# A change to a kernel

A Trainium2 kernel in Tile for eight cores. Each change is traced through the code before it is run; then its result is given, and at the end why.

## The inputs

From the reference program:

~~~python
kernel_name = 'mk_vit_tower_d1_tok_img768_r4_1944f4'
~~~

The reference program's inputs, by name, type and shape, before any split over the cores:

~~~text
x: bfloat16 [32, 3, 96, 96]
L0_tok_ln1_g: bfloat16 [768]
L0_tok_ln1_b: bfloat16 [768]
L0_tok_Wl: bfloat16 [768, 192]
L0_tok_bl: bfloat16 [192]
L0_tok_ln2_g: bfloat16 [192]
L0_tok_ln2_b: bfloat16 [192]
L0_attn_W_qkv: bfloat16 [192, 576]
L0_attn_b_qkv: bfloat16 [576]
L0_attn_W_out: bfloat16 [192, 192]
L0_attn_b_out: bfloat16 [192]
L0_ffn_w_router: bfloat16 [192, 8]
L0_ffn_wi: bfloat16 [8, 192, 768]
L0_ffn_wo: bfloat16 [8, 768, 192]
~~~

## The kernel

This version passes the check below.

~~~python
import ml_dtypes
import numpy as np
from concourse import mybir
from concourse.libnrt import PhysicalAddress, get_dma_mask_from_physical, logical_to_physical_core_id
BF = mybir.dt.bfloat16
F32 = mybir.dt.float32
ACT = mybir.ActivationFunctionType
ALU = mybir.AluOpType
AX = mybir.AxisListType
EPS = 1e-5
NEG = -30000.0
def input_shard_spec():
    return {"x": (("core_a", "core_b", "hbm"), None, None, None)}
class Consts:
    def __init__(self):
        self.cols, self.at, self.n = [], {}, 0
    def add(self, name, a):
        full = np.zeros((128, a.shape[1]), np.float32)
        full[: a.shape[0]] = a
        self.at[name] = (self.n, a.shape[0], a.shape[1])
        self.n += a.shape[1]
        self.cols.append(full)
    def array(self):
        return np.concatenate(self.cols, axis=1)
def make_consts():
    c = Consts()
    c.add("ident", np.eye(128))
    a = np.zeros((100, 36))
    pos = np.zeros((100, 72))
    for i in range(2):
        for q in range(36):
            a[64 * i + q, q + 1 :] = NEG
            pos[64 * i + q, 36 * i + q] = 1
    c.add("aneg", a)
    c.add("aneg3", np.concatenate([np.tile(a, (1, 3)), np.zeros((100, 20))], axis=1))
    c.add("pos", pos)
    sel = np.zeros((24, 8, 128))
    for g in range(8):
        for j in range(3):
            sel[3 * g + j, g, 36 * j : 36 * j + 36] = -1
    c.add("sel", sel.reshape(24, 1024))
    o = np.zeros((108, 2, 128))
    for p in range(108):
        j = p // 36
        for par in range(2):
            o[p, par, 48 * par + 16 * j : 48 * par + 16 * j + 16] = 1
    c.add("oblk", o.reshape(108, 256))
    c.add("tri", np.triu(np.ones((72, 72))))
    c.add("trs", np.triu(np.ones((72, 72)), 1))
    c.add("ones", np.ones((128, 96)))
    c.add("iota", np.tile(np.repeat(np.arange(1, 46) - 64, 8), (72, 1)))
    c.add("mark", np.concatenate([-64 * np.eye(72), np.zeros((72, 56))], axis=1))
    return c
def kernel(tc, ins, outs):
    nc = tc.nc
    out = outs[0]
    C = make_consts()
    cdram = nc.inline_tensor(C.array().astype(ml_dtypes.bfloat16), "cbf")
    km = np.zeros((128, 3), np.float32)
    for p in range(112):
        if p % 64 < 48:
            km[p, (p % 64) // 16] = 0.25
    fdram = nc.inline_tensor(np.concatenate([np.eye(128, dtype=np.float32), km], axis=1), "cf32")
    V, A, G, T, SP = nc.vector, nc.scalar, nc.gpsimd, nc.tensor, nc.sync
    with (
        tc.sbuf_pool(name="w", bufs=1) as wp,
        tc.psum_pool(name="ps", bufs=1) as pp,
    ):
        nbank = [0]
        def bank(i, shape, dt=F32):
            nbank[0] += 1
            return pp.tile(shape, dt, tag=f"b{i}", name=f"ps{nbank[0]}")
        def sb(shape, dt, name):
            return wp.tile(shape, dt, name=name)
        E = mybir.EngineType
        region = tc.manual_schedule(engines={E.PE, E.Activation, E.DVE, E.Pool})
        region.__enter__()
        xt = sb([112, 43, 96], BF, "xt")
        wg = sb([112, 8, 194], BF, "wg")
        fil = sb([128, 512], BF, "fil")
        selt = sb([16, 80], BF, "selt")
        V.memset(selt[:], 0.0)
        V.memset(fil[:].bitcast(F32), 0.0)
        V.memset(xt[32:64, 0:24].bitcast(F32), 0.0)
        V.memset(wg[32:64].bitcast(F32), 0.0)
        def warm(b, n, cols=512):
            f = bank(b, [128, 512])
            for _ in range(n):
                T.matmul(f[:, 0:cols], fil[:, 0:128], fil[:, 0:cols], start=True, stop=True)
        x = ins["x"]
        Wl = ins["L0_tok_Wl"]
        wl = sb([48, 16, 192], BF, "wl")
        gb = sb([16, 2, 48], BF, "gb")
        wl_src = Wl[:, :].rearrange("(p k c) e -> c p k e", c=3, k=16)
        xv = x[:, :, :, :].rearrange("b c (hp p1) w -> c p1 b hp w", p1=16)
        def ldx(eng, c, b):
            eng.dma_start(out=xt[16 * c : 16 * c + 16, 6 * b : 6 * b + 6, :], in_=xv[c, :, b])
        def ldw(eng, c):
            eng.dma_start(out=wl[16 * c : 16 * c + 16], in_=wl_src[c])
        A.preload_act_table_set("natural_log_exp_and_others")
        G.dma_start(out=gb[:, 0], in_=ins["L0_tok_ln1_g"][:].rearrange("(p k) -> p k", p=16))
        G.affine_select(
            out=selt[:],
            in_=selt[:],
            compare_op=ALU.not_equal,
            fill=1.0,
            base=32,
            pattern=[[-1, 80]],
            channel_multiplier=1,
        )
        G.dma_start(out=gb[:, 1], in_=ins["L0_tok_ln1_b"][:].rearrange("(p k) -> p k", p=16))
        for c in range(3):
            ldw(SP, c)
        ldx(G, 0, 0)
        ldx(G, 1, 0)
        for c, b in ((2, 0), (2, 1), (0, 1), (2, 2), (0, 2), (0, 3), (2, 3)):
            ldx(SP, c, b)
        for c, b in ((1, 1), (1, 2), (1, 3)):
            ldx(G, c, b)
        bl = sb([1, 192], BF, "bl")
        g2 = sb([72, 192], BF, "g2")
        b2 = sb([72, 192], BF, "b2")
        G.dma_start(out=bl[:], in_=ins["L0_tok_bl"][:].rearrange("(o d) -> o d", o=1))
        cb = sb([128, C.n], BF, "cb")
        wr = sb([96, 2, 8], BF, "wr")
        cf = sb([128, 131], F32, "cf")
        wq = sb([97, 2, 576], BF, "wq")
        wo_ = sb([97, 2, 192], BF, "wout")
        SP.dma_start(out=wr[:], in_=ins["L0_ffn_w_router"][:, :].rearrange("(k p) c -> p k c", k=2))
        SP.dma_start(out=wo_[0:96], in_=ins["L0_attn_W_out"][:, :].rearrange("(k p) c -> p k c", k=2))
        SP.dma_start(out=cb[:, 0:128], in_=cdram[:, 0:128])
        SP.dma_start(out=wq[0:96], in_=ins["L0_attn_W_qkv"][:, :].rearrange("(k p) c -> p k c", k=2))
        SP.dma_start(out=cb[:, 128:], in_=cdram[:, 128:])
        SP.dma_start(out=cf[:], in_=fdram[:, :])
        G.dma_start(out=g2[:], in_=ins["L0_tok_ln2_g"][:].partition_broadcast(72))
        G.dma_start(out=wo_[96:97, 1, :], in_=ins["L0_attn_b_out"][:].rearrange("(o d) -> o d", o=1))
        G.dma_start(out=b2[:], in_=ins["L0_tok_ln2_b"][:].partition_broadcast(72))
        G.dma_start(out=wq[96:97, 1, :], in_=ins["L0_attn_b_qkv"][:].rearrange("(o d) -> o d", o=1))
        wia = sb([128, 8, 768], BF, "wia")
        wib = sb([128, 8, 384], BF, "wib")
        wo = sb([128, 8, 2, 3, 192], BF, "wo")
        wi_src = ins["L0_ffn_wi"]
        for e in range(0, 8, 4):
            SP.dma_start(out=wia[:, e : e + 4], in_=wi_src[e : e + 4, 0:128, :].rearrange("e p f -> p e f"))
        for k in range(2):
            SP.dma_start(
                out=wib[64 * k : 64 * k + 64],
                in_=wi_src[:, 128:192, 384 * k : 384 * k + 384].rearrange("e p f -> p e f"),
            )
        for e0, e1 in ((0, 4), (4, 8)):
            SP.dma_start(
                out=wo[:, e0:e1].rearrange("p e k s d -> p (e k) (s d)"),
                in_=ins["L0_ffn_wo"][e0:e1, :, :].rearrange("e (k p s) d -> p (e k) (s d)", k=2, s=3),
            )
        def K(name):
            o, r, n = C.at[name]
            return cb[0:r, o : o + n]
        ident = K("ident")
        aneg, aneg3, pos = K("aneg"), K("aneg3"), K("pos")
        sel = K("sel").rearrange("p (g m) -> p g m", g=8)
        oblk = K("oblk").rearrange("p (a b) -> p a b", a=2)
        def wide(name):
            o = C.at[name][0]
            return cb[0:72, o : o + 128]
        tri, trs, mark, o72 = wide("tri"), wide("trs"), wide("mark"), wide("ones")
        iota = K("iota").rearrange("p (c e) -> p c e", e=8)
        identf = cf[:, 0:128]
        kmask = cf[0:128, 128:131]
        eps = sb([128, 1], F32, "eps")
        V.memset(eps[:], EPS)
        on = sb([112, 96], BF, "on")
        V.memset(on[:], 1.0)
        V.memset(wg[0:48, :, 192:193], 1.0)
        V.memset(wg[64:112, :, 192:193], 1.0)
        xnT = sb([97, 2, 144], BF, "xnT")
        aT = sb([97, 2, 256], BF, "aT")
        xz = sb([97, 2, 3, 4, 128], BF, "xz")
        vblk = [sb([108, 2, 2, 2, 128], BF, f"vblk{pr}") for pr in range(2)]
        kb = [sb([128, 4, 128], BF, f"kb{hh}") for hh in range(2)]
        wqk = sb([97, 2, 2, 2, 128], BF, "wqk")
        wkm = sb([97, 2, 512], BF, "wkm")
        eo = sb([128, 4, 192], BF, "eo")
        ht = sb([128, 8, 6, 64], BF, "ht")
        every = sb([72, 7, 2, 192], BF, "every")
        def sm(name, shape, dt=F32):
            return wp.tile(shape, dt, name=name)
        def rstd_of(name, var_ap, shape):
            ln, r = sm(name + "l", shape), sm(name + "r", shape)
            A.activation(ln[:], var_ap, ACT.Ln, bias=eps[0:72])
            A.activation(r[:], ln[:], ACT.Exp, scale=-0.5)
            return r
        A.copy(
            xz[:].rearrange("p c j i m -> p (c j i m)").bitcast(F32).rearrange("p (a b) -> p a b", b=256),
            fil[0:97].bitcast(F32).unsqueeze(1).to_broadcast([97, 6, 256]),
        )
        A.copy(
            xt[:, 24:43].rearrange("p (o r) k -> p o (r k)", o=1).bitcast(F32),
            fil[0:112, 0:32].bitcast(F32)[:, 0:1].unsqueeze(2).to_broadcast([112, 1, 912]),
        )
        V.memset(wqk[:].bitcast(F32), 0.0)
        V.memset(wkm[:].bitcast(F32), 0.0)
        warm(7, 5)
        gp = bank(0, [48, 16])
        gq = bank(4, [48, 16])
        gbk = gb[:].rearrange("p g (k c) -> p g k c", c=3)
        def spread(dst, which):
            for c in range(3):
                T.matmul(dst[:], selt[:, 32 - 16 * c : 80 - 16 * c], gbk[:, which, :, c], start=(c == 0), stop=(c == 2))
        gs = sb([48, 16], F32, "gs")
        b1s = sb([48, 16], BF, "b1s")
        spread(gp, 0)
        V.tensor_copy(gs[:], gp[:])
        warm(7, 2)
        spread(gq, 1)
        warm(7, 1)
        for k in range(8):
            if k == 2:
                V.tensor_copy(b1s[:], gq[:])
            for s in range(2):
                o = wg[64 * s : 64 * s + 48, k, 0:192]
                i, g = wl[:, 8 * s + k], gs[:, 8 * s + k : 8 * s + k + 1]
                who = "VAVVAVVVAVVAVVAV"[2 * k + s]
                if who == "V":
                    V.tensor_scalar(o, i, g, None, ALU.mult)
                else:
                    A.activation(o, i, ACT.Copy, scale=g)
        Bp, cp_ = bank(1, [72, 192]), bank(3, [72, 192])
        for k in range(16):
            T.matmul(Bp[:], b1s[:, k : k + 1].to_broadcast([48, 72]), wl[:, k], start=(k == 0), stop=False)
        for k in range(8):
            T.matmul(cp_[:], on[:, 0:72], wg[:, k, 0:192], start=(k == 0), stop=(k == 7))
        for r0, r1_ in ((0, 12), (12, 24)):
            V.tensor_copy(xt[64:112, r0:r1_, 0:88], xt[0:48, r0:r1_, 8:96])
        xw = xt[:].rearrange("p r (w k) -> p (r w) k", k=16)
        yb = [bank(i, [128, 193]) for i in (2, 6)]
        y = [b[0:72] for b in yb]
        e2b = bank(0, [128, 2])
        e2 = e2b[0:72]
        xq = [sb([112, 640], BF, f"xq{t}") for t in range(2)]
        for t in range(2):
            G.memset(xq[t][:, 576:640].bitcast(F32), 0.0)
        def sq_of(t):
            A.activation(
                xq[t][:, 0:576].rearrange("p (k w) -> p w k", k=8), xw[:, t:144:2, 0:8], ACT.Square
            )
        sq_of(0)
        woc = sb([97, 2, 192], BF, "woc")
        wnm = sb([97, 2], F32, "wnm")
        def y_of(t, ks):
            for k in ks:
                T.matmul(yb[t][:], xw[:, t:256:2, k], wg[:, k, 0:193], start=(k == 0), stop=(k == 7))
        def e2_of(t):
            for k in range(8):
                T.matmul(
                    e2b[:, t : t + 1], xq[t][:, 72 * k : 72 * k + 128], on[:, 0:1], start=(k == 0), stop=(k == 7)
                )
        def per_t(name, shape, dt=F32):
            return [sb(shape, dt, f"{name}{t}") for t in range(2)]
        nmu, msq, var = per_t("nmu", [72, 1]), per_t("msq", [72, 1]), per_t("var", [72, 1])
        z, yy, u, h, hc = (per_t(n, [72, 192]) for n in ("z", "yy", "u", "h", "hc"))
        lnt, r1, r2, r3w = per_t("lnt", [72, 3]), per_t("r1", [72, 1]), per_t("r2", [72, 1]), per_t("r3w", [72, 96], BF)
        st3, mv3 = per_t("st3", [72, 6]), per_t("mv3", [72, 2])
        def nmu_of(t):
            V.tensor_scalar(nmu[t][:], y[t][:, 192:193], -1.0 / 768, None, ALU.mult)
        def msq_of(t):
            V.scalar_tensor_tensor(msq[t][:], y[t][:, 192:193], -1.0 / 768, nmu[t][:], ALU.mult, ALU.mult)
        def mom(t):
            nmu_of(t)
            msq_of(t)
        def var_of(t):
            V.scalar_tensor_tensor(var[t][:], e2[:, t : t + 1], 1.0 / 768, msq[t][:], ALU.mult, ALU.subtract)
            A.activation(lnt[t][:, 0:1], var[t][:], ACT.Ln, bias=eps[0:72])
            A.activation(r1[t][:], lnt[t][:, 0:1], ACT.Exp, scale=-0.5)
        junk = sb([72, 192], F32, "junk")
        cs = sb([72, 192], F32, "cs")
        ys, nm, v2 = per_t("ys", [72, 1]), per_t("nm", [72, 1]), per_t("v2", [72, 1])
        def nm_of(t):
            V.tensor_scalar(nm[t][:], ys[t][:], -1.0 / 192, None, ALU.mult)
        def z_of(t):
            V.scalar_tensor_tensor(z[t][:], cs[:], nmu[t][:], y[t][:, 0:192], ALU.mult, ALU.add)
        def yy_of(t):
            V.scalar_tensor_tensor(yy[t][:], z[t][:], r1[t][:], Bp[:], ALU.mult, ALU.add, accum_out=ys[t][:])
        def ln2(t):
            A.activation(junk[:], yy[t][:], ACT.Square, bias=nm[t][:], accum_out=v2[t][:])
            A.activation(lnt[t][:, 1:2], v2[t][:], ACT.Ln, scale=1.0 / 192, bias=eps[0:72])
            A.activation(r2[t][:], lnt[t][:, 1:2], ACT.Exp, scale=-0.5)
        def u_of(t):
            V.scalar_tensor_tensor(u[t][:], yy[t][:], nm[t][:], g2[:], ALU.add, ALU.mult)
        def h_of(t):
            V.scalar_tensor_tensor(h[t][:], u[t][:], r2[t][:], b2[:], ALU.mult, ALU.add)
        def ln3(t):
            V.bn_stats(st3[t][:], h[t][:])
        def hc_of(t):
            V.tensor_scalar(hc[t][:], h[t][:], mv3[t][:, 0:1], None, ALU.subtract)
        def qk_weights(kc):
            r = 96 + kc
            src = wq[0:r, kc, 288:384].rearrange("p (a j c) -> p a j c", a=2, j=3)
            for a in range(2):
                dst = wkm[0:r, kc, 64 * a : 64 * a + 432].rearrange("p (j x) -> p j x", x=144)[:, :, 0:16]
                G.tensor_copy(dst, src[:, a])
            for qk in range(2):
                src = wq[0:r, kc, 192 * qk : 192 * qk + 192].rearrange("p (h a c) -> p h a c", h=2, a=2)
                dst = wqk[0:r, kc, qk].rearrange("p h (a c) -> p h a c", a=2)[:, :, :, 0:48]
                G.tensor_copy(dst, src)
        wrs = bank(5, [96, 8])
        woT = bank(4, [96, 2, 2, 98], BF)
        wrc = sb([96, 2, 8], F32, "wrc")
        wrp = sb([96, 2, 17], BF, "wrp")
        woTs = sb([96, 2, 2, 98], BF, "woTs")
        wrss = sb([96, 8], F32, "wrss")
        rawh = sb([8, 2, 72], F32, "rawh")
        rawp = sb([8, 2, 2, 128], BF, "rawp")
        wrf = sb([97, 2, 9], F32, "wrf")
        wrx = sb([97, 2, 17], F32, "wrx")
        wor = sb([97, 2, 2, 9], BF, "wor")
        G.memset(xnT[96:97, 1, :], 1.0)
        G.memset(wrp[:, :, 16:17], -1.0)
        y_of(0, range(8))
        e2_of(0)
        T.matmul(Bp[:], on[0:1, 0:72], bl[:], start=False, stop=True)
        y_of(1, range(8))
        A.copy(cs[:], cp_[:])
        qk_weights(0)
        qk_weights(1)
        sq_of(1)
        mom(0)
        var_of(0)
        z_of(0)
        e2_of(1)
        mom(1)
        yy_of(0)
        var_of(1)
        z_of(1)
        nm_of(0)
        ln2(0)
        u_of(0)
        yy_of(1)
        nm_of(1)
        for kc in range(2):
            T.matmul(wrs[:], on[0:96, 0:96], wr[:, kc], start=(kc == 0), stop=(kc == 1))
        for dh in range(2):
            for kc in range(2):
                r = 96 + kc
                T.transpose(woT[:, dh, kc, 0:r], wo_[0:r, kc, 96 * dh : 96 * dh + 96], ident[0:r, 0:r])
        ln2(1)
        A.copy(wrss[:], wrs[:])
        u_of(1)
        G.tensor_scalar(wrss[:], wrss[:], 1.0 / 192, None, ALU.mult)
        G.tensor_tensor(
            out=wrc[:], in0=wr[:], in1=wrss[:].unsqueeze(1).to_broadcast([96, 2, 8]), op=ALU.subtract
        )
        G.tensor_copy(wrp[:, :, 0:8], wrc[:])
        G.tensor_tensor(out=wrp[:, :, 8:16], in0=wrc[:], in1=wrp[:, :, 0:8], op=ALU.subtract)
        A.copy(woTs[:, :, 0, 0:96], woT[:, :, 0, 0:96])
        A.copy(woTs[:, :, 1, 0:97], woT[:, :, 1, 0:97])
        for hh in range(2):
            G.memset(kb[hh][:].bitcast(F32), 0.0)
        warm(7, 8)
        h_of(0)
        ln3(0)
        h_of(1)
        V.bn_aggr(mv3[0][:], st3[0][:])
        ln3(1)
        hc_of(0)
        V.bn_aggr(mv3[1][:], st3[1][:])
        hc_of(1)
        for t in range(2):
            A.activation(lnt[t][:, 2:3], mv3[t][:, 1:2], ACT.Ln, bias=eps[0:72])
            A.activation(r3w[t][:], lnt[t][:, 2:3].to_broadcast([72, 96]), ACT.Exp, scale=-0.5)
        S = [[bank(((1, 2), (7, 3))[hh][par], [100, 2, 3, 36]) for par in range(2)] for hh in range(1)]
        def s_mask(hh):
            for par in range(2):
                T.matmul(
                    S[hh][par][:].rearrange("p t j k -> p (t j) k"),
                    ident[0:100, 0:100],
                    aneg.unsqueeze(1).to_broadcast([100, 6, 36]),
                    start=True,
                    stop=True,
                )
        warm(7, 3)
        opb = [bank((5, 4)[t], [128, 488]) for t in range(2)]
        for t in range(2):
            T.matmul(opb[t][:], fil[:, 0:128], fil[:, 0:488], start=True, stop=True)
        s_mask(0)
        warm(7, 1)
        htp = [bank((0, 6)[t], [96, 2, 72]) for t in range(2)]
        r3p = bank(3, [96, 2, 72])
        hT = per_t("hT", [96, 2, 72])
        op = [o[0:72, 0:192] for o in opb]
        rhp = [o[0:8, 192:264] for o in opb]
        def op_h(t):
            T.matmul(op[t], ident[0:72, 0:72], hcp[t][:, 0], start=True, stop=False, skip_group_check=True)
            T.matmul(op[t], ident[0:72, 0:72], hcp[t][:, 1], start=False, stop=True, skip_group_check=True)
        def to_T(t):
            for kc in range(2):
                T.transpose(htp[t][:, kc], hc[t][:, 96 * kc : 96 * kc + 96], identf[0:72, 0:72])
        def to_r3(t):
            T.matmul(r3p[:, t], r3w[t][:], ident[0:72, 0:72], start=True, stop=True)
        def to_xnT(t):
            V.tensor_tensor(
                out=xnT[0:96, :, t::2],
                in0=hT[t][:],
                in1=r3p[:, t].unsqueeze(1).to_broadcast([96, 2, 72]),
                op=ALU.mult,
            )
        def raw_h(t):
            for kc in range(2):
                T.matmul(rhp[t], wrc[:, kc], hT[t][:, kc], start=(kc == 0), stop=(kc == 1))
        for t in range(2):
            to_T(t)
        for t in range(2):
            A.copy(hT[t][:], htp[t][:])
        for t in range(2):
            to_r3(t)
        hcp = per_t("hcp", [72, 2, 192], BF)
        for t in range(2):
            G.tensor_copy(hcp[t][:, 0], hc[t][:])
            G.tensor_tensor(out=hcp[t][:, 1], in0=hc[t][:], in1=hcp[t][:, 0], op=ALU.subtract)
        wrr = bank(7, [97, 2, 17])
        for kc in range(2):
            r = 96 + kc
            for dh in range(2):
                T.matmul(
                    wrr[0:r, kc], woTs[:, dh, kc, 0:r], wrp[:, dh], start=(dh == 0), stop=(dh == 1)
                )
        for t in range(2):
            to_xnT(t)
        A.copy(wrx[0:96, 0], wrr[0:96, 0])
        A.copy(wrx[0:97, 1], wrr[0:97, 1])
        raw_h(0)
        raw_h(1)
        for j in range(3):
            G.memset(xz[96:97, 1, j, :, 36 * j : 36 * j + 36], 1.0)
        for j in range(3):
            G.tensor_copy(
                xz[0:96, :, j, :, 36 * j : 36 * j + 36],
                xnT[0:96].rearrange("p c (i q) -> p c i q", i=4),
            )
        for kc in range(2):
            r = 96 + kc
            G.tensor_scalar(wnm[0:r, kc : kc + 1], wrx[0:r, kc, 16:17], 1.0 / 192, None, ALU.mult)
            G.tensor_tensor(out=wrf[0:r, kc, 0:8], in0=wrx[0:r, kc, 0:8], in1=wrx[0:r, kc, 8:16], op=ALU.add)
            G.tensor_scalar(wrf[0:r, kc, 8:9], wrx[0:r, kc, 16:17], -1.0 / 192, None, ALU.mult)
            G.tensor_copy(wor[0:r, kc, 0], wrf[0:r, kc])
            G.tensor_tensor(out=wor[0:r, kc, 1], in0=wrf[0:r, kc], in1=wor[0:r, kc, 0], op=ALU.subtract)
        qs = [sb([128, 144], BF, f"qs{hh}") for hh in range(2)]
        kp, kq = bank(7, [128, 144]), bank(6, [128, 3, 144])
        qp = [bank((3, 0)[hh], [128, 144]) for hh in range(2)]
        xnr = [xnT[0 : 96 + kc, kc] for kc in range(2)]
        def proj(dst, w):
            for kc in range(2):
                T.matmul(dst, w(kc, 96 + kc), xnr[kc], start=(kc == 0), stop=(kc == 1))
        proj(kp[:], lambda kc, r: wqk[0:r, kc, 1, 0])
        V.tensor_tensor(
            out=kb[0][:, :, 0:108].rearrange("p i (j k) -> p i j k", j=3),
            in0=kp[:].rearrange("p (i k) -> p i k", i=4).unsqueeze(2).to_broadcast([128, 4, 3, 36]),
            in1=kmask.unsqueeze(1).unsqueeze(3).to_broadcast([128, 4, 3, 36]),
            op=ALU.mult,
        )
        proj(qp[0][:], lambda kc, r: wqk[0:r, kc, 0, 0])
        A.copy(qs[0][:], qp[0][:])
        for j in range(3):
            proj(kq[:, j], lambda kc, r: wkm[0:r, kc, 128 * j : 128 * j + 128])
        A.activation(
            kb[1][:, :, 0:108].rearrange("p i (j k) -> p i j k", j=3),
            kq[:].rearrange("p j (i k) -> p i j k", i=4),
            ACT.Copy,
            scale=0.25,
        )
        for kc in range(2):
            r = 96 + kc
            A.activation(woc[0:r, kc], wo_[0:r, kc], ACT.Identity, bias=wnm[0:r, kc : kc + 1])
        proj(qp[1][:], lambda kc, r: wqk[0:r, kc, 0, 1])
        V.tensor_copy(qs[1][:], qp[1][:])
        mx = sb([100, 2, 2, 2, 3], BF, "mx")
        for t in range(2):
            A.copy(rawh[:, t], rhp[t])
        for pr in range(2):
            G.memset(vblk[pr][:].bitcast(F32), 0.0)
        for hh in range(2):
            G.memset(aT[:, hh, 144:256].bitcast(F32), 0.0)
        G.memset(aT[96:97, 1, 0:144], 1.0)
        G.memset(rawp[:].bitcast(F32), 0.0)
        G.tensor_copy(rawp[:, 0, :, 0:72], rawh[:])
        G.tensor_tensor(out=rawp[:, 1, :, 0:72], in0=rawh[:], in1=rawp[:, 0, :, 0:72], op=ALU.subtract)
        def s_of(hh):
            for im in range(4):
                for par in range(2):
                    t, i, b = im // 2, im % 2, 64 * par
                    T.matmul(
                        S[hh][par][64 * i : 64 * i + 36, t],
                        qs[hh][b : b + 48, 36 * im : 36 * im + 36],
                        kb[hh][b : b + 48, im, 0:108],
                        start=False,
                        stop=True,
                        skip_group_check=True,
                    )
            for par in range(2):
                V.tensor_reduce(mx[:, par, :, hh], S[hh][par][:], AX.X, ALU.max)
        s_of(0)
        S.append([bank((7, 3)[par], [100, 2, 3, 36]) for par in range(2)])
        s_mask(1)
        s_of(1)
        st_ = [bank((0, 6)[par], [128, 2, 4, 36]) for par in range(2)]
        for par in range(2):
            T.matmul(
                st_[par][:].rearrange("p h (t i) q -> p (h t) (i q)", t=2),
                aneg3,
                pos.unsqueeze(1).to_broadcast([100, 4, 72]),
                start=True,
                stop=True,
            )
        for hh in range(2):
            for im in range(4):
                for par in range(2):
                    b = 64 * par
                    T.matmul(
                        st_[par][:, hh, im],
                        kb[hh][b : b + 48, im],
                        qs[hh][b : b + 48, 36 * im : 36 * im + 36],
                        start=False,
                        stop=True,
                        skip_group_check=True,
                    )
        vps = [bank((1, 2)[pr], [128, 2, 4, 3, 16]) for pr in range(2)]
        def v_of(im):
            for j in range(3):
                for kc in range(2):
                    r = 96 + kc
                    T.matmul(
                        vps[im // 2][:, im % 2, :, j],
                        xz[0:r, kc, j, im],
                        wq[0:r, kc, 384:576].rearrange("p (g j d) -> p g j d", g=4, j=3)[:, :, j],
                        start=(kc == 0),
                        stop=(kc == 1),
                    )
        def v_out(pr, engs):
            for par, eng in enumerate(engs):
                base = vblk[pr][:].rearrange("p i h a c -> p (i h) (a c)")
                eng(
                    base[:, :, 176 * par : 176 * par + 48],
                    vps[pr][0:108].rearrange("p i (h a) j d -> p (i h) a (j d)", h=2)[:, :, par],
                )
        v_of(0)
        mxT = sb([24, 128], BF, "mxT")
        tp = bank(7, [24, 100], BF)
        T.transpose(tp[:], mx[:].rearrange("p a t h j -> p (a t h j)"), ident[0:100, 0:100])
        V.tensor_copy(mxT[:, 0:100], tp[:])
        v_of(1)
        v_out(0, (V.tensor_copy, V.tensor_copy))
        op_h(0)
        pT = [sb([128, 2, 4, 36], BF, f"pT{par}") for par in range(2)]
        mxi = mxT[:].rearrange("p (i q) -> p i q", i=2)[:, :, 0:36]
        for par in range(2):
            for hh in range(2):
                for t in range(2):
                    T.matmul(
                        st_[par][:, hh, 2 * t : 2 * t + 2],
                        sel[:, 4 * par + 2 * t + hh],
                        mxi,
                        start=False,
                        stop=True,
                        skip_group_check=True,
                    )
        v_of(2)
        v_of(3)
        for hh in range(2):
            for par in range(2):
                A.activation(pT[par][:, hh], st_[par][:, hh], ACT.Exp)
        v_out(1, (V.tensor_copy, V.tensor_copy))
        dn = [bank((3, 7)[hh], [128, 144]) for hh in range(2)]
        av = [bank((1, 2)[hh], [128, 144]) for hh in range(2)]
        ld, rd = per_t("ld", [96, 144]), per_t("rd", [96, 144])
        for hh in range(2):
            for par in range(2):
                T.matmul(
                    dn[hh][:],
                    oblk[:, par],
                    pT[par][0:108, hh].rearrange("p i q -> p (i q)"),
                    start=(par == 0),
                    stop=(par == 1),
                )
            A.activation(ld[hh][:], dn[hh][0:96], ACT.Ln)
        warm(6, 1)
        for hh in range(2):
            A.activation(rd[hh][:], ld[hh][:], ACT.Exp, scale=-1.0)
        for hh in range(2):
            for im in range(4):
                for par in range(2):
                    T.matmul(
                        av[hh][:, 36 * im : 36 * im + 36],
                        vblk[im // 2][:, im % 2, hh, par],
                        pT[par][0:108, hh, im],
                        start=(par == 0),
                        stop=(par == 1),
                    )
        for hh in range(2):
            V.tensor_tensor(out=aT[0:96, hh, 0:144], in0=av[hh][0:96], in1=rd[hh][:], op=ALU.mult)
        op_h(1)
        rawb = bank(0, [128, 2, 9])
        raw = rawb[0:72]
        for pt in range(2):
            for t in range(2):
                T.matmul(
                    rawb[:, t, 0:8],
                    rawp[:, pt, t],
                    ident[0:8, 0:8],
                    start=(t == 0 and pt == 0),
                    stop=True,
                    skip_group_check=True,
                )
        def logit(hh):
            r = 96 + hh
            for t in range(2):
                for pt in range(2):
                    T.matmul(
                        rawb[:, t],
                        aT[0:r, hh, t::2],
                        wor[0:r, hh, pt],
                        start=False,
                        stop=True,
                        skip_group_check=True,
                    )
        def oproj(hh):
            r = 96 + hh
            for t in range(2):
                T.matmul(
                    opb[t][:, 0:192], aT[0:r, hh, t::2], woc[0:r, hh], start=False, stop=True, skip_group_check=True
                )
        for hh in range(2):
            logit(hh)
        for hh in range(2):
            oproj(hh)
        warm(7, 1)
        xn2 = per_t("xn2", [72, 192], BF)
        top = sb([72, 2, 8], F32, "top")
        M = sb([72, 2, 2, 8], BF, "M")
        var4 = sm("var4", [72, 2])
        for t in range(2):
            V.max(top[:, t], raw[:, t, 0:8])
        V.tensor_tensor(
            out=M[:],
            in0=raw[:, :, 0:8].unsqueeze(2).to_broadcast([72, 2, 2, 8]),
            in1=top[:, :, 0:2].unsqueeze(3).to_broadcast([72, 2, 2, 8]),
            op=ALU.is_equal,
        )
        ex, dl = sb([72, 2, 8], F32, "ex"), sb([72, 2, 8], F32, "dl")
        den, rden, gr = sm("den", [72, 2]), sm("rden", [72, 2]), sm("gr", [72, 2])
        mean = per_t("mean", [72, 1])
        V.tensor_tensor(
            out=dl[:], in0=raw[:, :, 0:8], in1=top[:, :, 0:1].to_broadcast([72, 2, 8]), op=ALU.subtract
        )
        for t in range(2):
            V.tensor_tensor(out=mean[t][:], in0=raw[:, t, 8:9], in1=mv3[t][:, 0:1], op=ALU.add)
        for t in range(2):
            A.copy(xn2[t][:], op[t])
        sqj = per_t("sqj", [72, 192])
        for t in range(2):
            A.activation(sqj[t][:], op[t], ACT.Square, scale=192.0**-0.5, accum_out=var4[:, t : t + 1])
        r4 = rstd_of("r4", var4[:], [72, 2])
        pbb = bank(3, [128, 2, 2, 8])
        pb = pbb[0:72]
        T.matmul(
            pbb[:].rearrange("p t k e -> p t (k e)"),
            tri,
            M[:, 0].rearrange("p k e -> p (k e)").unsqueeze(1).to_broadcast([72, 2, 16]),
            start=True,
            stop=True,
        )
        T.matmul(pbb[:, 0], trs, M[:, 1], start=False, stop=True, skip_group_check=True)
        T.matmul(pbb[:, 1], tri, M[:, 1], start=False, stop=True, skip_group_check=True)
        for t in range(2):
            T.matmul(
                pbb[:, :, 1],
                o72,
                M[:, t, 0].unsqueeze(1).to_broadcast([72, 2, 8]),
                start=False,
                stop=True,
                skip_group_check=True,
            )
        T.matmul(pbb[:], mark, M[:].rearrange("p t k e -> p (t k e)"), start=False, stop=True, skip_group_check=True)
        warm(7, 3)
        D = per_t("D", [72, 45, 8], BF)
        De = per_t("De", [72, 8, 64], BF)
        for t in range(2):
            G.memset(De[t][:].bitcast(F32), 0.0)
        G.memset(ht[:].bitcast(F32), 0.0)
        G.memset(every[:].bitcast(F32), 0.0)
        pf = sb([72, 2, 8], BF, "pf")
        V.tensor_reduce(pf[:], pb.rearrange("p t k e -> p t e k"), AX.X, ALU.min)
        def slots(t):
            V.tensor_tensor(
                out=D[t][:],
                in0=iota,
                in1=pf[:, t].unsqueeze(1).to_broadcast([72, 45, 8]),
                op=ALU.is_equal,
            )
        slots(0)
        slots(1)
        for t in range(2):
            G.tensor_copy(De[t][:, :, 0:45], D[t][:].rearrange("p c e -> p e c"))
        V.tensor_tensor(out=dl[:], in0=dl[:], in1=r4[:].unsqueeze(2).to_broadcast([72, 2, 8]), op=ALU.mult)
        ein = [sb([128, 8, 45], BF, f"ein{kc}") for kc in range(2)]
        eps_ = [bank((2, 6)[kc], [128, 45, 8]) for kc in range(2)]
        for t in range(2):
            T.matmul(eps_[0][:], xn2[t][:, 0:128], D[t][:], start=(t == 0), stop=(t == 1))
        for t in range(2):
            T.matmul(eps_[1][:], xn2[t][:, 64:192], D[t][:], start=(t == 0), stop=(t == 1))
        def ein_out(eng, e0, e1):
            eng(ein[0][:, e0:e1], eps_[0][:].rearrange("p c e -> p e c")[:, e0:e1])
        ein_out(A.copy, 0, 1)
        ein_out(A.copy, 1, 3)
        ein_out(A.copy, 3, 8)
        A.activation(ex[:], dl[:], ACT.Exp)
        def ein1_out(k, eng):
            eng(ein[1][64 * k : 64 * k + 64], eps_[1][64:128].rearrange("p c e -> p e c"))
        ein1_out(0, V.tensor_copy)
        ein1_out(1, A.copy)
        V.tensor_reduce(den[:], ex[:], AX.X, ALU.add)
        V.reciprocal(rden[:], den[:])
        G.tensor_tensor(out=gr[:], in0=rden[:], in1=r4[:], op=ALU.mult)
        gate = sb([72, 2, 8], BF, "gate")
        G.tensor_tensor(out=gate[:], in0=ex[:], in1=gr[:].unsqueeze(2).to_broadcast([72, 2, 8]), op=ALU.mult)
        groups = ((0, 2, 1, 3), (2, 5, 7, 2), (5, 8, 0, 6))
        hp = []
        for e0, e1, b0, b1 in groups:
            hp.append([bank(b, [128, e1 - e0, 3, 45]) for b in (b0, b1)])
        def first(g, k, ea, eb):
            e0 = groups[g][0]
            for e, s in ((e, s) for e in range(ea, eb) for s in range(3)):
                T.matmul(
                    hp[g][k][:, e - e0, s],
                    wia[:, e, 384 * k + s : 384 * k + 384 : 3],
                    ein[0][:, e],
                    start=(e == e0 and s == 0),
                    stop=False,
                    skip_group_check=True,
                )
        for e in range(2):
            for k in range(2):
                first(0, k, e, e + 1)
        for g, k in ((1, 0), (1, 1), (2, 0)):
            first(g, k, *groups[g][0:2])
        cT = sb([128, 2, 4, 72], BF, "cT")
        gs_ = sb([128, 4], F32, "gs_")
        cpT = [opb[t][:, 192:480].rearrange("p (r n) -> p r n", r=4) for t in range(2)]
        gp_ = opb[0][:, 480:488].rearrange("p (r j) -> p r j", j=2)
        for t in range(2):
            for pr in range(4):
                dp = De[t][:, 2 * pr : 2 * pr + 2].rearrange("p e c -> p (e c)")
                T.matmul(cpT[t][:, pr], dp, ident[0:72, 0:72], start=False, stop=True, skip_group_check=True)
        first(2, 1, *groups[2][0:2])
        for t in range(2):
            for pr in range(4):
                dp = De[t][:, 2 * pr : 2 * pr + 2].rearrange("p e c -> p (e c)")
                T.matmul(
                    gp_[:, pr], dp, gate[:, t, 2 * pr : 2 * pr + 2], start=False, stop=True, skip_group_check=True
                )
        for j in range(2):
            V.tensor_copy(gs_[64 * j : 64 * j + 64, :], gp_[64 * j : 64 * j + 64, :, j])
        for (e0, e1, _, _), hg in zip(groups, hp):
            for e in range(e0, e1):
                for s in range(3):
                    for k in range(2):
                        r = slice(64 * k, 64 * k + 64)
                        T.matmul(
                            hg[k][:, e - e0, s],
                            wib[r, e, s::3],
                            ein[1][r, e],
                            start=False,
                            stop=True,
                            skip_group_check=True,
                        )
            A.activation(ht[:, e0:e1, 0:3, 0:45], hg[0][:], ACT.Relu)
            V.tensor_scalar(ht[:, e0:e1, 3:6, 0:45], hg[1][:], 0.0, None, ALU.max)
        for t in range(2):
            A.copy(cT[:, t], cpT[t])
        zps = [bank((1, 3, 7, 2)[pr], [128, 192]) for pr in range(4)]
        for pr in range(4):
            for f in range(6):
                k, s = f // 3, f % 3
                for j in range(2):
                    T.matmul(
                        zps[pr][64 * j : 64 * j + 64],
                        ht[:, 2 * pr + j, f],
                        wo[:, 2 * pr + j, k, s],
                        start=(f == 0),
                        stop=(f == 5),
                        skip_group_check=True,
                    )
            if pr % 2:
                A.activation(eo[:, pr], zps[pr][:], ACT.Copy, scale=gs_[:, pr : pr + 1])
            else:
                V.tensor_scalar(eo[:, pr], zps[pr][:], gs_[:, pr : pr + 1], None, ALU.mult)
        res = sb([72, 2, 192], BF, "res")
        for pr in range(4):
            for t in range(2):
                T.matmul(op[t], cT[:, t, pr], eo[:, pr], start=False, stop=True, skip_group_check=True)
        V.tensor_scalar(res[:, 0], op[0], mean[0][:], None, ALU.add)
        A.activation(res[:, 1], op[1], ACT.Identity, bias=mean[1][:])
        region.__exit__(None, None, None)
        with tc.collective(replica_groups=[list(range(8))], shared_outs=[every[:]], sems=1) as cc:
            for arm in tc.SwitchCoreId([mybir.EngineType.Pool], n=128):
                rank = arm.logical % 8
                total = 0
                if rank == 0:
                    cc.wait_entry_barrier(synchronizes=[every[:]])
                    for r in range(1, 8):
                        src = logical_to_physical_core_id(arm.logical - rank + r)
                        total += bin(get_dma_mask_from_physical(src, arm.pa.phys)).count("1")
                    cc.wait_inc(cc.sems[0], total, acquire=[every[:]])
                else:
                    dst = PhysicalAddress.from_phys(logical_to_physical_core_id(arm.logical - rank))
                    cc.remote_dma(
                        every[:, rank - 1],
                        res[:],
                        remote_sem=cc.sems[0],
                        pid=dst.pnc,
                        routing_id=dst.rid,
                        dma_engine_mask=get_dma_mask_from_physical(arm.pa.phys, dst.phys),
                    )
        ov = out[:, :, :].rearrange("(r i) n d -> r (i n d)", r=8).rearrange("r (p f) -> p r f", p=72)
        SP.dma_start(out=ov[:, 0], in_=res[:].rearrange("p t d -> p (t d)"))
        SP.dma_start(out=ov[:, 1:8], in_=every[:].rearrange("p r t d -> p r (t d)"))
~~~

## The check

Each version is built for the chip and then run in the instruction-level simulator with its race detector on. The run must end, and the outputs must be finite and agree with the reference within bounds. A version can fail by a data race, a semaphore race, a deadlock, NaN or inf, wrong values, a read of memory that it has not written, or a refusal by the build. The simulator fills memory that was never written with NaN and refuses most reads of bytes that still belong to an earlier tile. Tile gives a tile its slot at its first write; tiles of one tag take their slots in the order in which the code first writes them, while other ready work may be reordered; a deadlock over slots is found when the kernel is built. The race detector takes semaphore waits and drains, with what follows from them, as order. Queue order serves between TensorE's matmuls and transposes, except in the row-tile case below; on another engine it does not order a compute instruction's write after an earlier compute instruction's read, whatever the distance. It also counts as data races, when nothing orders them, two engines on one PSUM bank and 32-partition quadrant, reads included; two matmuls from different row tiles of one tiling mode into one bank and quadrant; and two Pool instructions in which different Q7 cores both read or both write the same 16 partitions, the cores being counted from each operand's start partition. A wait on an engine's compute instruction covers its earlier compute instructions. Most reads of SBUF or PSUM bytes last written under another tensor's name are refused, padding included.

## Change 1, to the kernel above

~~~diff
--- before.py
+++ after.py
@@ -227,8 +227,10 @@
         Bp, cp_ = bank(1, [72, 192]), bank(3, [72, 192])
         for k in range(16):
             T.matmul(Bp[:], b1s[:, k : k + 1].to_broadcast([48, 72]), wl[:, k], start=(k == 0), stop=False)
-        for k in range(8):
-            T.matmul(cp_[:], on[:, 0:72], wg[:, k, 0:192], start=(k == 0), stop=(k == 7))
+        def colsum(ks):
+            for k in ks:
+                T.matmul(cp_[:], on[:, 0:72], wg[:, k, 0:192], start=(k == 0), stop=(k == 7))
+        colsum(range(6))
         for r0, r1_ in ((0, 12), (12, 24)):
             V.tensor_copy(xt[64:112, r0:r1_, 0:88], xt[0:48, r0:r1_, 8:96])
         xw = xt[:].rearrange("p r (w k) -> p (r w) k", k=16)
@@ -316,17 +318,28 @@
         G.memset(xnT[96:97, 1, :], 1.0)
         G.memset(wrp[:, :, 16:17], -1.0)
         y_of(0, range(8))
+        colsum(range(6, 8))
         e2_of(0)
+        y_of(1, range(8))
         T.matmul(Bp[:], on[0:1, 0:72], bl[:], start=False, stop=True)
-        y_of(1, range(8))
+        e2_of(1)
+        sq_of(1)
         A.copy(cs[:], cp_[:])
         qk_weights(0)
+        for hh in range(2):
+            G.memset(kb[hh][:].bitcast(F32), 0.0)
+        for pr in range(2):
+            G.memset(vblk[pr][:].bitcast(F32), 0.0)
+        for j in range(3):
+            G.memset(xz[96:97, 1, j, :, 36 * j : 36 * j + 36], 1.0)
+        for hh in range(2):
+            G.memset(aT[:, hh, 144:256].bitcast(F32), 0.0)
+        G.memset(aT[96:97, 1, 0:144], 1.0)
+        G.memset(rawp[:].bitcast(F32), 0.0)
         qk_weights(1)
-        sq_of(1)
         mom(0)
         var_of(0)
         z_of(0)
-        e2_of(1)
         mom(1)
         yy_of(0)
         var_of(1)
@@ -353,8 +366,6 @@
         G.tensor_tensor(out=wrp[:, :, 8:16], in0=wrc[:], in1=wrp[:, :, 0:8], op=ALU.subtract)
         A.copy(woTs[:, :, 0, 0:96], woT[:, :, 0, 0:96])
         A.copy(woTs[:, :, 1, 0:97], woT[:, :, 1, 0:97])
-        for hh in range(2):
-            G.memset(kb[hh][:].bitcast(F32), 0.0)
         warm(7, 8)
         h_of(0)
         ln3(0)
@@ -382,7 +393,6 @@
         for t in range(2):
             T.matmul(opb[t][:], fil[:, 0:128], fil[:, 0:488], start=True, stop=True)
         s_mask(0)
-        warm(7, 1)
         htp = [bank((0, 6)[t], [96, 2, 72]) for t in range(2)]
         r3p = bank(3, [96, 2, 72])
         hT = per_t("hT", [96, 2, 72])
@@ -429,8 +439,6 @@
         A.copy(wrx[0:97, 1], wrr[0:97, 1])
         raw_h(0)
         raw_h(1)
-        for j in range(3):
-            G.memset(xz[96:97, 1, j, :, 36 * j : 36 * j + 36], 1.0)
         for j in range(3):
             G.tensor_copy(
                 xz[0:96, :, j, :, 36 * j : 36 * j + 36],
@@ -467,20 +475,14 @@
             ACT.Copy,
             scale=0.25,
         )
+        proj(qp[1][:], lambda kc, r: wqk[0:r, kc, 0, 1])
+        V.tensor_copy(qs[1][:], qp[1][:])
+        mx = sb([100, 2, 2, 2, 3], BF, "mx")
+        for t in range(2):
+            A.copy(rawh[:, t], rhp[t])
         for kc in range(2):
             r = 96 + kc
             A.activation(woc[0:r, kc], wo_[0:r, kc], ACT.Identity, bias=wnm[0:r, kc : kc + 1])
-        proj(qp[1][:], lambda kc, r: wqk[0:r, kc, 0, 1])
-        V.tensor_copy(qs[1][:], qp[1][:])
-        mx = sb([100, 2, 2, 2, 3], BF, "mx")
-        for t in range(2):
-            A.copy(rawh[:, t], rhp[t])
-        for pr in range(2):
-            G.memset(vblk[pr][:].bitcast(F32), 0.0)
-        for hh in range(2):
-            G.memset(aT[:, hh, 144:256].bitcast(F32), 0.0)
-        G.memset(aT[96:97, 1, 0:144], 1.0)
-        G.memset(rawp[:].bitcast(F32), 0.0)
         G.tensor_copy(rawp[:, 0, :, 0:72], rawh[:])
         G.tensor_tensor(out=rawp[:, 1, :, 0:72], in0=rawh[:], in1=rawp[:, 0, :, 0:72], op=ALU.subtract)
         def s_of(hh):
@@ -581,7 +583,7 @@
                     stop=(par == 1),
                 )
             A.activation(ld[hh][:], dn[hh][0:96], ACT.Ln)
-        warm(6, 1)
+        warm(6, 2)
         for hh in range(2):
             A.activation(rd[hh][:], ld[hh][:], ACT.Exp, scale=-1.0)
         for hh in range(2):
~~~

### Trace

1. Hunks in order.
 - `colsum(ks)` replaces the loop into `cp_` (bank 3); k 0..5 stay in place.
 - After `y_of(0, range(8))`, the PE order becomes `colsum(range(6, 8))`, `e2_of(0)`, `y_of(1)`, the `bl` matmul into `Bp` (bank 1), `e2_of(1)`. Then comes `sq_of(1)`, then `A.copy(cs...)`. The old later calls of `sq_of(1)` and `e2_of(1)` go.
 - Pool memsets of `kb`, `vblk`, `xz` row 96, `aT` and `rawp` move up between the two `qk_weights` calls, and the old ones go.
 - `warm(7, 1)` after `s_mask(0)` goes (bank 7).
 - The `woc` activations move below `proj(qp[1])`, the `qs[1]` copy and the `rawh` copies.
 - `warm(6, 1)` becomes `warm(6, 2)` (bank 6).

2. Does splitting the column sum break accumulation? k=0 has start, k=1..5 add, then 6 and 7 add, with stop at k=7. Between them PE writes the `y[0]` bank, 2. No start lands in bank 3 until `r3p`, which is later, and `A.copy(cs[:], cp_[:])` follows the k=7 matmul. The split is sound.

3. Does moving the `bl` matmul behind `y_of(1)` hurt `Bp`? `y_of(1)` starts in bank 6 and `e2_of` in bank 0; bank 1 sees no start between `Bp` k=0 and the `bl` matmul. `yy_of(0)` is still later in the code. Nothing is lost there.

4. What feeds `e2_of(1)` at its new place? It issues, for k=0, `T.matmul(e2b[:, 1:2], xq[1][:, 0:128], on[:, 0:1], start=True)`; for k=4, columns 288:416; for k=7, columns 504:632. The writers of `xq[1]` in the printed code are `G.memset(xq[t][:, 576:640]...)` for t=1 and `sq_of(1)`, which fills columns 0:576. The early call in the opening section is `sq_of(0)` only, and it writes `xq[0]`.

5. Is there any other call of `sq_of(1)` before that read? The diff deletes the one after `qk_weights(1)` and adds one on the line directly after `e2_of(1)`. In the code's order the eight matmuls of `e2_of(1)` therefore come first and `sq_of(1)` second. For t=1, columns 0:576 have no writer at all before the read.

6. Could the ordering machinery still place the square first? Dependencies follow the traced order. A read traced before a write gets a write-after-read edge, so ACT's `sq_of(1)` waits for the matmuls of `e2_of(1)`, and the matmuls wait only for the Pool memset of 576:640 and for `on`. `xq1` is its own named tile in a bufs=1 pool, so no older contents under that name exist. The k=0 matmul reads 128 columns on 112 partitions that were never written. With NaN fill, `e2[:, 1:2]` would be NaN, and would go through `var_of(1)` to `r1[1]`. The unwritten read itself is met before those results.

7. Pool block: are the moved memsets legal and early enough? `kb` is first read after the `kp` product; `vblk` is written later by `v_out`. `xz` row 96 overwrites the zeros of the `A.copy` into `xz`, which is traced earlier on another engine, so a semaphore orders it. `aT` columns 144:256 and row 96 columns 0:144 are disjoint bytes. `rawp` is zeroed before the later `G.tensor_copy(rawp[:, 0, :, 0:72], ...)`. The tiles `vblk`, `xz`, `aT` and `rawp` are all created before the block. These close.

8. Removing `warm(7, 1)`: its tile `f` fed nobody, and `wrr` still takes bank 7 after the earlier warm tile. `warm(6, 2)` writes one bank-6 tile twice with start, after `st_[1]` has been read by the Exp; the next tile there is `eps_[1]`. The extra matmul only repeats a write on PE in order.

9. Moving `woc`: it needs `wnm`, written by Pool earlier in the code, and `wo_`; its first reader is `oproj`. The copies of `rhp` into `rawh` move ahead of it on ACT and read opb banks finished by `raw_h`. No new dependency cycle appears: `G.tensor_copy(rawp...)` waits on `rawh`, which does not wait on `woc`.

10. Weighing: the only fault is `e2_of(1)` reading `xq[1]` columns 0:576 ahead of their sole writer, and it holds on every schedule. Meeting it as an unwritten read is likelier than meeting it as a NaN downstream. The forecast is a failure on a read of never-written memory.

Verdict before the run: it reads memory that it has not written, or goes out of bounds (chance of passing: 3 in 100).

### Result

The version read memory that it had not written, or went out of bounds.

~~~text
concourse.bass_interp.WorkerFailure: Worker process crashed during simulation: 1 (exit code 1), 2 (exit code 1), 3 (exit code 1), 4 (exit code 1), 5 (exit code 1), 6 (exit code 1), 7 (exit code 1), 8 (exit code 1)
Worker 1 raised RuntimeError: Attempt to read data for sbuf tensor xq1_252 (id: 40) accessed memory that's uninitialized
(The other workers' errors are in this exception's `raised`, and on stderr.)
~~~

## Trying a fix

Steps 4 to 6 found this fault. The message's `xq1_252` (id 40), reported by worker 1, is the tile `xq[1]` that `e2_of(1)` reads before `sq_of(1)` fills it; all eight workers crashed. The repair needs only the square traced first, with both calls kept early.

~~~diff
--- before.py
+++ after.py
@@ -323,6 +323,6 @@
         y_of(1, range(8))
         T.matmul(Bp[:], on[0:1, 0:72], bl[:], start=False, stop=True)
+        sq_of(1)
         e2_of(1)
-        sq_of(1)
         A.copy(cs[:], cp_[:])
         qk_weights(0)
~~~

With `sq_of(1)` first, columns 0:576 of `xq[1]` have a writer and the Pool memset covers 576:640, so every 128-column read is filled. ScalarE needs nothing from `e2_of(1)` for the square, so no cycle arises. Bank 0 is still ordered before `var_of(0)` reads it, and the start for column 1 leaves column 0's data. The remaining risk is a hidden fault among the moved Pool memsets; their tiles are distinct or their bytes disjoint, so passing is likely. Chance of passing: 92 in 100.

The patched version passed the check.

The run confirms that squaring first cures the fault; the patched version was not run on a chip. The patch adds no order beyond what the data needs and gives up no part of the change: both calls stay ahead of `A.copy(cs[:], cp_[:])`. The printed code shows no other place with the same slip. The moved memsets, the split sum and the warm matmuls passed only together, so none is proven alone.

## Why change 1 failed

The deciding rule comes from the code's traced order: a read traced before a write is not made to wait for it, and the write waits for the read instead. Before the change, `sq_of(1)` stood after `qk_weights(1)` and ahead of `z_of(0)` and `e2_of(1)`, which gave the matmuls a write to wait for.

On a chip the failing version would be harmed too (not run): the matmuls would sum whatever SBUF held, so the variance of the second half would be wrong without an error.

The trace in hindsight. The forecast was right, and by the real cause. Steps 4 to 6 decided it: the reader's columns, the missing writer, and the dependency direction. Step 6 took the NaN as a downstream effect and the unwritten read as met first; the message agrees. The failing run left the doubts closed in steps 2, 3 and 7 to 9 untested; the patched version, which keeps those edits, passed the same check with all of them together.

To carry over. When a change moves a consumer or its producer, check that the producer's call still stands before the consumer's in the traced order. If it does not, the consumer reads what earlier lines left in those bytes, or bytes that were never written, unless another line writes the values it needs first.
